# A change to a kernel

A Trainium2 kernel in raw Bass. Each change is traced through the code before it is run; then its result is given, and at the end why.

## The inputs

From the reference program:

~~~python
kernel_name = 'mk_cond_resid_d2_seqx_r8_217b00'
~~~

The reference program's inputs, by name, type and shape:

~~~text
x: float32 [32, 32, 512]
itok_Bx16_0_63: int32 [32, 16]
itok_B_207_1644: int32 [32]
itok_B_0_15: int32 [32]
L0_cond_Wq: float32 [4096, 512]
L0_cond_Wk: float32 [1024, 512]
L0_cond_Wv: float32 [1024, 512]
L0_cond_Wo: float32 [512, 4096]
L0_cond_q_norm_w: float32 [128]
L0_cond_k_norm_w: float32 [128]
L0_cond_k_cache: float32 [64, 32, 8, 128]
L0_cond_v_cache: float32 [64, 32, 8, 128]
L1_cond_weights: float32 [16, 32, 32]
~~~

## The kernel

This version passes the check below. Parts that the changes do not touch are left out, as marked.

~~~python
from contextlib import ExitStack
import numpy as np
import concourse.bass as bass
from concourse import mybir
F32 = mybir.dt.float32
F32R = mybir.dt.float32r
I32 = mybir.dt.int32
ALU = mybir.AluOpType
ACT = mybir.ActivationFunctionType
AX = mybir.AxisListType
P = 128
B, S, HID = 32, 32, 512
D, HQ, HK = 128, 32, 8
R = HQ // HK
PAGES, PSIZE, NPP = 64, 32, 16
# ... lines 16 to 19 left out
TOK = B * S
TILES = TOK // P
BT = P // S
KC = HID // P
NC_ = 512
CHUNKS = 2 * HK * D // NC_ + HQ * D // NC_
EPS = 1e-6
# ... lines 27 to 33 stand in the diff
MAGIC = 1.5 * 2.0 ** 23
PI2_A = 6.28125
PI2_B = float(np.float32(np.floor((2 * np.pi - PI2_A) * 2.0 ** 20) / 2.0 ** 20))
PI2_C = float(np.float32(2 * np.pi - PI2_A - PI2_B))
class Unit:
    def __init__(self, base, j):
        self.base, self.j = base, j
    def back(self, n):
        return Unit(self.base, self.j - n)
    def n(self, plus=0):
        return self.base + (self.j + plus)
    def static(self):
        return isinstance(self.base, int)
    def within(self, end):
        return not self.static() or 0 <= self.n() < end
    def slot(self, k):
        return self.j % k
def wait(eng, sem, value):
    if not isinstance(value, int) or value > 0:
        eng.wait_ge(sem, value)
def waits(eng, passed, pairs):
    for sem, v in pairs:
        wait(eng, sem, v)
    eng.sem_inc(passed, 1)
class Scope:
    def __init__(self, nc):
        self.nc, self.ctx = nc, ExitStack()
    def sb(self, name, shape, dt=F32):
        return self.ctx.enter_context(self.nc.sbuf_tensor(name, shape, dt))
    def ps(self, name, shape, dt=F32):
# ... lines 64 to 69 stand in the diff
        sb, sem = self.sb, self.sem
        self.ident = sb("ident", [P, P])
        self.q_scale = sb("q_scale", [P, UNITS])
        self.q_nscale = sb("q_nscale", [P, UNITS])
        self.table = sb("table", [1, B * NPP], I32)
        self.page_i = sb("page_i", [P, B * VCH], I32)
        self.slot_of_p = sb("slot_of_p", [P, 1])
        self.v_row = sb("v_row", [P, B * VCH], I32)
# ... lines 78 to 83 stand in the diff
        self.wo_raw = sb("wo_raw", [P, 2, R, HID])
# ... lines 85 to 90 stand in the diff
    return nc.values_load_multi_w_load_instructions(table[0:1, bass.ds(b * NPP, NPP)], engines=(mybir.EngineType.SP,),
                                                    min_val=0, max_val=PAGES - 1,
                                                    skip_runtime_bounds_check_because="a page number is below PAGES, and the DMA that uses it is checked")[1]
def gather_values(nc, sh, v_c, par, chunks):
    for c in chunks:
        nc.gpsimd.indirect_dma_start(sh.v_raw[:, par, c, :], None, v_c, bass.IndirectOffsetOnAxis(sh.row_now[:, par, c:c + 1], 0),
# ... lines 97 to 102 stand in the diff
    s = Scope(nc)
    sb, sem = s.sb, s.sem
    with s.ctx:
        def part(buf, at, n, shape, names):
# ... lines 107 to 111 left out
        TD, TH = TILES * D, TILES * D // 2
# ... lines 113 to 116 left out
        w_raw = sh.wo_raw
        w_hi = sb("w_hi", [P, 2, KC, NC_], F32R)
        w_lo = sb("w_lo", [P, 2, KC, NC_], F32R)
# ... lines 120 to 127 left out
        rope_c = part(v1, 0, 2 * TD, [2, TILES], "qtd")
        rope_s = part(v1, 2 * TD, 2 * TD, [2, TILES], "qtd")
        sq = part(spare, 0, 2 * NC_, [2], "sn")
        raw = part(spare, 2 * NC_, 2 * NC_, [2], "sn")
        m1 = part(spare, 4 * NC_, 2 * NC_, [2], "sn")
        m2 = part(spare, 6 * NC_, 2 * NC_, [2], "sn")
        rp = part(spare, 8 * NC_, 4 * NC_, [4], "sn")
        outb = part(spare, 12 * NC_, 4 * NC_, [4], "sn")
        page_f = sb("page_f", [P, B * VCH])
# ... lines 137 to 143 stand in the diff
        x_in, w0_in = [sem(f"x_in{k}") for k in range(KC)], [sem(f"w0_in{k}") for k in range(KC)]
        small_in, ident_in, page_cast = sem("small_in"), sem("ident_in"), sem("page_cast")
        w_in = [sem("w_in0"), sem("w_in1")]
        x_hi_done, x_split = sem("x_hi_done"), sem("x_split")
        w0_hi_done, w0_split = sem("w0_hi_done"), sem("w0_split")
        w_hi_done, w_split = sem("w_hi_done"), sem("w_split")
        tab, trig = sem("tab"), sem("trig")
        mm_done, qp_read, m1_done = sem("mm_done"), sem("qp_read"), sem("m1_done")
        sq_done = sem("sq_done")
# ... lines 153 to 160 stand in the diff
            if not u.static():
                return "q"
            return "v" if u.n() < KU else "k" if u.n() < 2 * KU else "q"
        def turned(u):
            return u.n(-KU)
        def run(eng, step, lag):
            pairs = NU // TRIP
# ... lines 168 to 177 left out
        def _(sp):
            for k in range(KC):
                sp.dma_start(x_raw[:, k, :], xT[:, k, :]).then_inc(x_in[k], 16)
                sp.dma_start(w_raw[:, 0, k, :], w_all[0][:, k, :]).then_inc(w0_in[k], 16)
            for bl in range(BT):
                src = seq_tile[bl * TILES:(bl + 1) * TILES].partition_broadcast(S)
                sp.dma_start(pos_i[bl * S:(bl + 1) * S, :], src).then_inc(small_in, 16)
# ... lines 185 to 196 left out
            def early_pages(u):
                b, n = (u.n() - TRIP) // 8, u.j % 8 * 2
                if n == 0:
                    if b == 0:
                        sp.wait_ge(sh.attn_in, ATTN_IN)
                        sp.wait_ge(x_split, KC)
# ... lines 203 to 205 left out
                for i in (n, n + 1):
                    sp.dma_start(sh.k_raw[:, b, i, :], kT[bass.ds(early_page[i], 1)].rearrange("o d c -> d (o c)")).then_inc(sh.k_in[b], 16)
            def step(u):
                if u.static() and TRIP <= u.n() < 2 * TRIP:
                    early_pages(u)
                if u.slot(TILES) == 2 and (not u.static() or u.n() // TILES + 2 < CHUNKS):
                    chunk = Unit(u.base // TILES, u.j // TILES)
                    slot = (u.j // TILES) % 2
                    if chunk.static() and chunk.n() == 0:
                        sp.wait_ge(w0_split, KC)
                    wait(sp, w_split, chunk.n())
                    sp.dma_start(w_raw[:, slot, :, :], w_all[bass.ds(chunk.n(2), 1)].rearrange("o p k n -> p (o k) n")).then_inc(w_in[slot], 16)
                v = u.back(2)
                if not v.within(NU):
                    return
                o = v.slot(4)
                wait(sp, t_evac, v.n(1))
                tile = v.j % TILES
                if kind(v) == "v":
                    chunk = v.n() // TILES
                    dst = v_f[tile * P:(tile + 1) * P, chunk * NC_:(chunk + 1) * NC_]
                    src = outb[:, o, :]
                else:
                    col = (v.base // TILES + (v.j // TILES - 2)) * P
# ... lines 230 to 238 stand in the diff
                if u.within(NU):
                    if u.slot(TILES) == 0:
                        wait(pe, w_split, u.base // TILES + u.j // TILES)
                    wait(pe, qp_read, u.n(-3))
                    tile, slot = u.j % TILES, (u.j // TILES) % 2
                    cols = slice(tile * P, (tile + 1) * P)
                    bank = QP[u.slot(4)]
                    for k in range(KC):
                        if u.static() and u.n() == 0:
                            pe.wait_ge(x_split, k + 1)
                            pe.wait_ge(w0_split, k + 1)
                        nc.tensor.matmul(bank[:, :], x_hi[:, k, cols], w_hi[:, slot, k, :], start=(k == 0), stop=False)
                        nc.tensor.matmul(bank[:, :], x_hi[:, k, cols], w_lo[:, slot, k, :], start=False, stop=False)
                        mm = nc.tensor.matmul(bank[:, :], x_lo[:, k, cols], w_hi[:, slot, k, :], start=False, stop=(k == KC - 1))
                    mm.then_inc(mm_done, 1)
                v = u.back(2)
                if v.within(NU) and kind(v) != "v":
                    if v.static() and v.n() == KU:
                        pe.wait_ge(ident_in, 16)
                    wait(pe, rp_done, turned(v) + 1)
                    wait(pe, t_evac, v.n(-3))
                    for h in range(4):
                        tr = nc.tensor.transpose(TP[v.slot(4)][:, h * P:(h + 1) * P], rp[:, v.slot(4), h * D:(h + 1) * D], ident[:, :])
                    tr.then_inc(t_done, 1)
            run(pe, step, 2)
        @block.scalar
        def _(act):
# ... lines 266 to 270 left out
            def step(u):
# ... lines 272 to 275 left out
                if u.within(NU):
                    bank = QP[u.slot(4)]
                    wait(act, mm_done, u.n(1))
                    if kind(u) == "v":
                        o = u.slot(4)
                        wait(act, out_sent[o], u.n(-o) * 4)
                        nc.scalar.copy(outb[:, o, :], bank[:, :]).then_inc(qp_read, 1)
                    else:
                        wait(act, ss_done, turned(u) - 1)
                        nc.scalar.activation(sq[:, u.slot(2), :], bank[:, :], ACT.Square).then_inc(sq_done, 1)
                        wait(act, m1_done, turned(u) - 1)
                        wait(act, m2_done, turned(u) - 1)
                        nc.scalar.copy(raw[:, u.slot(2), :], bank[:, :]).then_inc(qp_read, 1)
                v = u.back(2)
                if v.within(NU):
                    if kind(v) == "v":
                        wait(act, qp_read, v.n(1))
                        act.sem_inc(t_evac, 1)
                    else:
                        o = v.slot(4)
                        wait(act, t_done, turned(v) + 1)
                        wait(act, out_sent[o], v.n(-o) * 4)
# ... lines 298 to 303 stand in the diff
            nc.gpsimd.memset(minus_half[:, :], -0.5).then_inc(const_set, 1)
            pool.wait_ge(const_set, 1)
            def step(u):
                if kind(u) == "v":
                    return
                n, p2, qk = turned(u), u.slot(2), int(kind(u) == "k")
                tile = u.j % TILES
                wait(pool, qp_read, u.n(1))
                wait(pool, rp_done, n - 1)
                r, o = heads4(raw[:, p2, :]), heads4(m2[:, p2, :])
                for half in range(2):
                    a, c = half * 64, (1 - half) * 64
                    tt = nc.gpsimd.tensor_tensor(o[:, :, a:a + 64], r[:, :, c:c + 64],
                                                 rope_s[:, qk, tile:tile + 1, a:a + 64].to_broadcast([P, 4, 64]), ALU.mult)
                tt.then_inc(m2_done, 1)
                wait(pool, ms_done, n + 1)
                if qk:
                    rs = k_rs[:, p2, :]
                else:
                    rs = q_rs[:, tile, bass.ds((u.base // TILES + (u.j // TILES - 4)) * 4, 4)]
                nc.gpsimd.tensor_tensor(rs, ms[:, p2, :], minus_half[:, :], ALU.pow).then_inc(rs_done, 1)
# ... lines 325 to 328 left out
            gather_values(nc, sh, v_c, 0, range(VCH))
            run(pool, step, 0)
        @block.vector
        def _(dve):
            link = [0]
            def then(ins):
# ... lines 335 to 348 stand in the diff
                dve.wait_ge(w0_hi_done, k + 1)
                nc.vector.tensor_tensor(w_lo[:, 0, k, :], w_raw[:, 0, k, :], w_hi[:, 0, k, :].bitcast(F32), ALU.subtract).then_inc(w0_split, 1)
            dve.wait_ge(small_in, 16 * (BT + 4))
            then(nc.vector.tensor_copy(pos_f[:, :], pos_i[:, :]))
            then(nc.vector.tensor_scalar(pos_f[:, :], pos_f[:, :], sh.slot_of_p[:, :], None, ALU.add))
            then(nc.vector.tensor_tensor(ang[:, :, :], pos_f[:, :].unsqueeze(2).to_broadcast([P, TILES, D // 2]),
                                         inv[:, :].unsqueeze(1).to_broadcast([P, TILES, D // 2]), ALU.mult))
# ... lines 356 to 365 left out
            dve.wait_ge(sh.attn_in, ATTN_IN)
            nc.vector.tensor_scalar(page_f[:, :], sh.page_i[:, :], float(PSIZE), sh.slot_of_p[:, :], ALU.mult, ALU.add).then_inc(page_cast, 1)
            dve.wait_ge(page_cast, 1)
            nc.vector.tensor_copy(sh.v_row[:, :], page_f[:, :]).then_inc(sh.rows_done, 1)
            def rope_tables():
                dve.wait_ge(trig, 2)
                for qk in range(2):
# ... lines 373 to 375 left out
                    nc.vector.tensor_tensor(rope_c[:, qk, :, 64:128], cos_t[:, :, :], w2, ALU.mult)
                    nc.vector.scalar_tensor_tensor(rope_s[:, qk, :, 0:64], sin_t[:, :, :], -1.0, w2, ALU.mult, ALU.mult)
                    last = nc.vector.tensor_tensor(rope_s[:, qk, :, 64:128], sin_t[:, :, :], w1, ALU.mult)
                last.then_inc(tab, 1)
                dve.wait_ge(tab, 2)
            def step(u):
                if u.static() and u.n() == 6:
# ... lines 383 to 408 stand in the diff
                if qk:
                    nc.vector.tensor_tensor(m1[:, p2, :], m1[:, p2, :], m2[:, p2, :], ALU.add).then_inc(add_done, 1)
                    wait(dve, add_done, n + 1)
                    wait(dve, rs_done, n + 1)
                    nc.vector.tensor_tensor(heads4(rp[:, u.slot(4), :]), heads4(m1[:, p2, :]),
                                            k_rs[:, p2, :].unsqueeze(2).to_broadcast([P, 4, D]), ALU.mult).then_inc(rp_done, 1)
# ... lines 415 to 438 stand in the diff
        q_lo = sb("q_lo", [P, NS, P], F32R)
        seq_f = sb("seq_f", [P, B])
        mask = sb("mask", [P, 2, KEYS])
        score = sb("score", [P, 2, KEYS])
        prob = sb("prob", [P, NS, KEYS])
        pn = sb("pn", [P, 2, KEYS])
        top_s = sb("top_s", [P, NS])
        nbias = sb("nbias", [P, NS])
        total = sb("total", [P, NS])
        rtotal = sb("rtotal", [P, NS])
        pT = sb("pT", [P, 2, 5 * P])
        o_out = sb("o_out", [P, 2, HK * P])
        SP_ = [s.ps(f"scores{i}", [P, 2, 512]) for i in range(2)]
        TPa = s.ps("probsT", [P, 5 * P + 384])
# ... lines 453 to 465 stand in the diff
                step(Unit(0, j))
            with eng.Fori(1, looped) as trip:
                for j in range(TRIP):
                    step(Unit(trip * TRIP, j))
            for j in range(UNITS - looped * TRIP + lag):
                step(Unit(looped * TRIP, j))
        def batch(u):
            return (u.base // HK) + u.j // HK
        def trips(u, plus=1):
            return (u.base // TRIP) + (u.j // TRIP + plus)
# ... lines 476 to 519 stand in the diff
                if u.within(UNITS):
                    p2, p4 = u.slot(2), u.slot(NS)
                    wait(pe, klo_done, u.n(1))
                    wait(pe, khi_done, u.n(1))
                    wait(pe, qlo_done, u.n(1))
# ... lines 525 to 533 left out
                if v.within(UNITS):
# ... lines 535 to 538 left out
                    nc.tensor.transpose(TPa[0:S, 4 * P:5 * P], pn[:, v.slot(2), CACHED:KEYS], ident[:, :]).then_inc(pt_done, 1)
                w = u.back(4)
                if w.within(UNITS):
                    par, h = (w.j // HK) % 2, w.j % HK
                    hd = slice(h * D, (h + 1) * D)
                    if h == 0:
                        wait(pe, v_in[par], trips(w) * (16 * VCH))
                        wait(pe, vf_in[par], trips(w) * 16)
# ... lines 547 to 551 left out
                    nc.tensor.matmul(out, v_fresh[:, par, hd], pT[0:S, w.slot(2), 4 * P:5 * P], start=False, stop=True).then_inc(pv_done, 1)
            run(pe, step, 4)
        @block.scalar
        def _(act):
            def step(u):
                v = u.back(3)
                if v.within(UNITS):
                    wait(act, pt_done, v.n(1))
                    wait(act, pv_done, v.n(-1))
                    nc.scalar.copy(pT[:, v.slot(2), 0:4 * P], TPa[:, 0:4 * P])
                    nc.scalar.copy(pT[0:S, v.slot(2), 4 * P:5 * P], TPa[0:S, 4 * P:5 * P]).then_inc(pt_evac, 1)
                if u.within(UNITS):
                    wait(act, bias_done, u.n(1))
                    wait(act, pn_done, u.n(-3))
                    nc.scalar.activation(prob[:, u.slot(NS), :], score[:, u.slot(2), :], ACT.Exp,
                                         bias=nbias[:, u.slot(NS):u.slot(NS) + 1], scale=q_scale[:, bass.ds(u.n(), 1)],
                                         accum_out=total[:, u.slot(NS):u.slot(NS) + 1]).then_inc(exp_done, 1)
                w = u.back(4)
                if w.within(UNITS):
                    par, h = (w.j // HK) % 2, w.j % HK
                    if h == 0:
                        wait(act, o_sent[par], trips(w, 0) * 16)
                    wait(act, pv_done, w.n(1))
                    nc.scalar.copy(o_out[:, par, h * P:(h + 1) * P], OP[:, w.slot(2), 0:P]).then_inc(o_evac, 1)
            run(act, step, 4)
        @block.gpsimd
# ... lines 578 to 584 stand in the diff
                        wait(pool, pv_done, x.n())
# ... lines 586 to 592 stand in the diff
                    waits(pool, pool_passed, landed + [(s_done, u.n(-3)), (klo_done, u.n(-3))])
                    nc.gpsimd.tensor_scalar(k_hi[:, p4, :].rearrange("p (n c) -> p n c", c=PSIZE),
                                            k_raw[:, par, :, h * PSIZE:(h + 1) * PSIZE], 1.0, 1.0, ALU.mult, ALU.mult).then_inc(khi_done, 1)
                v = u.back(4)
                if v.within(UNITS):
                    waits(pool, pool_passed, [(rec_done, v.n(1)), (pt_done, v.n(-1))])
                    nc.gpsimd.tensor_scalar(pn[:, v.slot(2), :], prob[:, v.slot(NS), :], rtotal[:, v.slot(NS):v.slot(NS) + 1], 1.0,
                                            ALU.mult, ALU.mult).then_inc(pn_done, 1)
            run(pool, step, 4, straight_end=True)
        @block.vector
        def _(dve):
            dve.wait_ge(sh.attn_in, ATTN_IN)
            nc.vector.tensor_copy(seq_f[:, :], sh.seq_i[:, :]).then_inc(seq_cast, 1)
# ... lines 606 to 612 stand in the diff
                        wait(dve, q_in[par], trips(u) * 16)
                    wait(dve, s_done, u.n(-3))
                    nc.vector.tensor_copy(q_hi[:, p4, :], q_raw[:, par, h * P:(h + 1) * P]).then_inc(qhi_done, 1)
                    wait(dve, khi_done, u.n(1))
                    nc.vector.tensor_tensor(k_lo[:, p4, :].rearrange("p (n c) -> p n c", c=PSIZE),
                                            k_raw[:, par, :, h * PSIZE:(h + 1) * PSIZE],
                                            k_hi[:, p4, :].bitcast(F32).rearrange("p (n c) -> p n c", c=PSIZE), ALU.subtract).then_inc(klo_done, 1)
                    wait(dve, qhi_done, u.n(1))
                    nc.vector.tensor_tensor(q_lo[:, p4, :], q_raw[:, par, h * P:(h + 1) * P], q_hi[:, p4, :].bitcast(F32), ALU.subtract).then_inc(qlo_done, 1)
                v = u.back(2)
                if v.within(UNITS):
                    par, h, p4 = (v.j // HK) % 2, v.j % HK, v.slot(NS)
                    if h == 0:
                        wait(dve, max_done, v.n(-HK))
                        nc.vector.tensor_scalar(mask[:, par, 0:CACHED], sh.key[:, :], seq_f[:, bass.ds(batch(v), 1)], MASKED,
                                                ALU.is_ge, ALU.mult).then_inc(mask_done, 1)
# ... lines 629 to 634 left out
                    nc.vector.tensor_tensor(nbias[:, p4:p4 + 1], top_s[:, p4:p4 + 1], sh.q_nscale[:, bass.ds(v.n(), 1)], ALU.mult).then_inc(bias_done, 1)
                w = u.back(3)
                if w.within(UNITS):
                    p4 = w.slot(NS)
                    wait(dve, exp_done, w.n(1))
# ... lines 640 to 654 stand in the diff
        blocks = sb("blocks", [P, TILES, P])
        Y = [s.ps(f"Y{i}", [P, HID]) for i in range(TILES)]
        x_in, cond_in, zeroed, mix_in = sem("x_tok_in"), sem("cond_in"), sem("zeroed"), sem("mix_in")
        ohi_done, whi_done, parts_done, tile_done = sem("ohi_done"), sem("whi_done"), sem("parts_done"), sem("tile_done")
        res_done, mix_done, y_done, stored = sem("res_done"), sem("mixed"), sem("y_done"), sem("stored")
        def run(eng, step):
            for j in range(2 * R):
                step(Unit(0, j))
            with eng.Fori(1, HK // 2) as trip:
                for j in range(2 * R):
                    step(Unit(trip * (2 * R), j))
        block = s.ctx.enter_context(nc.Block())
        @block.sync
        def _(sp):
            def load(par, g, before):
# ... lines 670 to 675 stand in the diff
            sp.wait_ge(zeroed, 1)
            for b in range(B):
                c = sp.value_load(cond_sb[0:1, b:b + 1], min_val=0, max_val=15)
                q = (b % BT) * S
                sp.dma_start(blocks[q:q + S, b // BT, q:q + S], mix[bass.ds(c, 1)].rearrange("o c d -> c (o d)")).then_inc(mix_in, 16)
            with sp.Fori(1, HK // 2) as trip:
# ... lines 682 to 692 left out
        def _(dve):
            def step(u):
                par, r, p2 = (u.j // R) % 2, u.j % R, u.slot(2)
                if r == 0:
# ... lines 697 to 710 stand in the diff
                if t < TILES:
                    dve.wait_ge(tile_done, (HQ - 1) * TILES + t + 1)
                    nc.vector.tensor_tensor(x_sb[:, t, :], x_sb[:, t, :], Y[t][:, :], ALU.add).then_inc(res_done, 1)
                if t >= 2:
                    dve.wait_ge(mix_done, t - 1)
                    nc.vector.tensor_tensor(y_sb[:, t - 2, :], x_sb[:, t - 2, :], Y[t - 2][:, :], ALU.add).then_inc(y_done, 1)
        @block.tensor
        def _(pe):
# ... lines 719 to 730 stand in the diff
                pe.wait_ge(res_done, t + 1)
                nc.tensor.matmul(Y[t][:, :], blocks[:, t, :], x_sb[:, t, :], start=True, stop=True).then_inc(mix_done, 1)
def program(nc, xT, x_tok, w_all, woT, seq, seq_tile, pages, page_of_chunk, cond, q_w, k_w, kT, v_c, mix, inv_freq, sidx, iota, eye, out):
    kq_f = nc.dram_tensor("kq_fresh", [B, D, HK * S + HK * P], F32).ap()
    v_f = nc.dram_tensor("v_fresh_all", [B, S, HK * D], F32).ap()
    o_f = nc.dram_tensor("heads_out", [B, D, HK * P], F32).ap()
# ... lines 737 to 744 stand in the diff
    a = {k: np.asarray(v) for k, v in inputs.items()}
    cont = np.ascontiguousarray
    x = a["x"].reshape(TOK, HID)
    w_all = np.concatenate([a["L0_cond_Wv"], a["L0_cond_Wk"], a["L0_cond_Wq"]], axis=0)
    half = np.arange(0, D, 2, dtype=np.float32) / np.float32(D)
    arrays = {
        "xT": cont(x.T.reshape(KC, P, TOK).transpose(1, 0, 2)),
# ... lines 752 to 775 left out
~~~

## The check

Each version is built for the chip and then run in the instruction-level simulator with its race detector on. The run must end, and the outputs must be finite and agree with the reference within bounds. A version can fail by a data race, a semaphore race, a deadlock, NaN or inf, wrong values, a read of memory that it has not written, or a refusal by the build. The simulator fills memory that was never written with NaN and refuses most reads of bytes that still belong to an earlier tile. The race detector takes semaphore waits and drains, with what follows from them, as order. Queue order serves between TensorE's matmuls and transposes, except in the row-tile case below; on another engine it does not order a compute instruction's write after an earlier compute instruction's read, whatever the distance. It also counts as data races, when nothing orders them, two engines on one PSUM bank and 32-partition quadrant, reads included; two matmuls from different row tiles of one tiling mode into one bank and quadrant; and two Pool instructions in which different Q7 cores both read or both write the same 16 partitions, the cores being counted from each operand's start partition. A wait on an engine's compute instruction covers its earlier compute instructions. Most reads of SBUF or PSUM bytes last written under another tensor's name are refused, padding included.

## Change 1, to the kernel above

~~~diff
--- before.py
+++ after.py
@@ -27,7 +27,10 @@
 SCALE = 1.0 / float(np.sqrt(D))
 MASKED = -1e30
 UNITS = B * HK
+HI_AT = (1, 3, 4, 5)
+LO_AT = (2, 4, 5, 6)
 GATHER_LAG = 6
+GATHER_AT = (1, 3, 5, 6)
 ATTN_IN = 16 * (3 + BT)
 VCH = CACHED // P
 TRIP = 16
@@ -64,6 +67,13 @@
         return self.ctx.enter_context(self.nc.psum_tensor(name, shape, dt))
     def sem(self, name):
         return self.ctx.enter_context(self.nc.semaphore(name))
+class Split(Scope):
+    def __init__(self, nc):
+        super().__init__(nc)
+        self.o_hi = self.sb("o_hi_even", [P, TOK], F32R)
+        self.o_lo = self.sb("o_lo_even", [P, TOK], F32R)
+        self.w_hi = self.sb("wo_hi_even", [P, HID], F32R)
+        self.w_lo = self.sb("wo_lo_even", [P, HID], F32R)
 class Shared(Scope):
     def __init__(self, nc):
         super().__init__(nc)
@@ -78,6 +88,9 @@
         self.row_now = sb("row_now", [P, 2, VCH], I32)
         self.seq_i = sb("seq_i", [P, B], I32)
         self.key = sb("key", [P, CACHED])
+        self.q_rs = sb("q_rs", [P, TILES, HQ])
+        self.q_raw = sb("q_raw", [P, 2, HK * P])
+        self.v_fresh = sb("v_fresh", [S, 2, HK * D])
         self.k_raw = sb("k_raw", [P, 2, NPG, HK * PSIZE])
         self.v_raw = sb("v_raw", [P, 2, VCH, HK * D])
         self.o_raw = sb("o_raw", [P, 2, B, R * S])
@@ -85,6 +98,10 @@
         self.attn_in, self.rows_done, self.row_set = sem("attn_in"), sem("rows_done"), sem("row_set")
         self.k_in = [sem("k_in0"), sem("k_in1")]
         self.v_in = [sem("v_in0"), sem("v_in1")]
+        self.q_in = [sem("q_in0"), sem("q_in1")]
+        self.vf_in = [sem("vf_in0"), sem("vf_in1")]
+        self.kqv_sent = [sem(f"kqv_sent{i}") for i in range(4)]
+        self.o_sent = [sem("o_sent0"), sem("o_sent1")]
         self.o_in = [sem("o_in0"), sem("o_in1")]
         self.wo_in = [sem("wo_in0"), sem("wo_in1")]
 def page_numbers(nc, table, b):
@@ -97,6 +114,19 @@
                                      bounds_check=PAGES * PSIZE - 1).then_inc(sh.v_in[par], 16)
 def place_rows(nc, sh, b, par):
     nc.gpsimd.tensor_copy(sh.row_now[:, par, :], sh.v_row[:, bass.ds(b * VCH, VCH)]).then_inc(sh.row_set, 1)
+def split_views(hi, lo, src, first, last):
+    b = slice(first, last)
+    return hi.rearrange("p (b s) -> p b s", s=S)[:, b, :], lo.rearrange("p (b s) -> p b s", s=S)[:, b, :], src[:, b, :]
+def load_heads(nc, sh, o_f, first, last):
+    for par in range(2):
+        nc.sync.wait_ge(sh.o_sent[par], 16 * last // 2)
+    for g in range(2):
+        nc.sync.dma_start(sh.o_raw[:, g, first:last, :], o_f[first:last, :, g * P:(g + 1) * P].rearrange("b d c -> d b c")).then_inc(sh.o_in[g], 16)
+def load_fresh(nc, sh, kq_f, par, b):
+    nc.sync.dma_start(sh.q_raw[:, par, :], kq_f[bass.ds(b, 1), :, HK * S:].rearrange("o d c -> d (o c)")).then_inc(sh.q_in[par], 16)
+    nc.sync.dma_start(sh.k_raw[:, par, NPP, :], kq_f[bass.ds(b, 1), :, 0:HK * S].rearrange("o d c -> d (o c)")).then_inc(sh.k_in[par], 16)
+def load_fresh_v(nc, sh, v_f, par, b):
+    nc.sync.dma_start(sh.v_fresh[:, par, :], v_f[bass.ds(b, 1)].rearrange("o s c -> s (o c)")).then_inc(sh.vf_in[par], 16)
 def heads4(ap):
     return ap.rearrange("p (h d) -> p h d", d=D)
 def project(nc, sh, xT, w_all, seq_tile, seq, inv_freq, sidx, q_w, k_w, pages, page_of_chunk, kT, v_c, iota, ident_d, kq_f, v_f):
@@ -137,7 +167,7 @@
         ss = sb("ss", [P, 2, 4])
         ms = sb("ms", [P, 2, 4])
         k_rs = sb("k_rs", [P, 2, 4])
-        q_rs = sb("q_rs", [P, TILES, HQ])
+        q_rs = sh.q_rs
         minus_half = sb("minus_half", [P, 4])
         QP = [s.ps(f"QP{i}", [P, NC_]) for i in range(4)]
         TP = [s.ps(f"TP{i}", [P, NC_]) for i in range(4)]
@@ -153,8 +183,8 @@
         ss_done, ms_done, rs_done = sem("ss_done"), sem("ms_done"), sem("rs_done")
         m2_done, add_done, rp_done = sem("m2_done"), sem("add_done"), sem("rp_done")
         t_done, t_evac = sem("t_done"), sem("t_evac")
-        out_sent = [sem(f"out_sent{i}") for i in range(4)]
-        const_set, table_step, scale_moved = sem("const_set"), sem("table_step"), sem("scale_moved")
+        out_sent = sh.kqv_sent
+        const_set, table_step = sem("const_set"), sem("table_step")
         KU = 2 * TILES
         NU = CHUNKS * TILES
         def kind(u):
@@ -230,9 +260,12 @@
                     dst = kq_f[tile * BT:(tile + 1) * BT, :, bass.ds(col, P)].rearrange("b d c -> d b c")
                     src = outb[:, o, :].rearrange("p (b c) -> p b c", b=BT)
                 sp.dma_start(dst, src).then_inc(out_sent[o], 16)
+                if v.static() and v.n() == NU - TILES + 3:
+                    sp.wait_ge(out_sent[0], 16 * ((NU - TILES) // 4 + 1))
+                    for b in range(2):
+                        load_fresh(nc, sh, kq_f, b, b)
+                        load_fresh_v(nc, sh, v_f.rearrange("(b s) c -> b s c", s=S), b, b)
             run(sp, step, 2)
-            for o in range(4):
-                sp.wait_ge(out_sent[o], 16 * NU // 4)
         @block.tensor
         def _(pe):
             def step(u):
@@ -298,6 +331,12 @@
                         dst = outb[:, o, :].rearrange("p (b r s) -> p r b s", b=BT, r=4)
                         src = TP[v.slot(4)][:, :].rearrange("p (r b s) -> p r b s", b=BT, r=4)
                         nc.scalar.copy(dst, src).then_inc(t_evac, 1)
+                nxt, tile = Unit(u.base // TILES, u.j // TILES + 1), u.j % TILES
+                if tile in HI_AT and (not nxt.static() or nxt.n() < CHUNKS):
+                    slot, k = nxt.j % 2, HI_AT.index(tile)
+                    if k == 0:
+                        wait(act, w_in[slot], (nxt.base // 2 + (nxt.j // 2 + slot)) * 16)
+                    nc.scalar.copy(w_hi[:, slot, k, :], w_raw[:, slot, k, :]).then_inc(w_hi_done, 1)
             run(act, step, 2)
         @block.gpsimd
         def _(pool):
@@ -335,14 +374,6 @@
                 link[0] += 1
                 ins.then_inc(table_step, 1)
                 dve.wait_ge(table_step, link[0])
-            def split_w_piece(slot, k, part, chunk):
-                if part == 0:
-                    nc.vector.tensor_copy(w_hi[:, slot, k, :], w_raw[:, slot, k, :]).then_inc(w_hi_done, 1)
-                else:
-                    wait(dve, w_hi_done, chunk.n(-1) * KC + (k + 1))
-                    ins = nc.vector.tensor_tensor(w_lo[:, slot, k, :], w_raw[:, slot, k, :], w_hi[:, slot, k, :].bitcast(F32), ALU.subtract)
-                    if k == KC - 1:
-                        ins.then_inc(w_split, 1)
             for k in range(KC):
                 dve.wait_ge(x_hi_done, k + 1)
                 nc.vector.tensor_tensor(x_lo[:, k, :], x_raw[:, k, :], x_hi[:, k, :].bitcast(F32), ALU.subtract).then_inc(x_split, 1)
@@ -383,26 +414,24 @@
                     rope_tables()
                 p2, tile = u.slot(2), u.j % TILES
                 nxt = Unit(u.base // TILES, u.j // TILES + 1)
-                if not nxt.static() or nxt.n() < CHUNKS:
-                    slot = (u.j // TILES + 1) % 2
-                    if tile == 0:
-                        wait(dve, w_in[slot], (nxt.base // 2 + (nxt.j // 2 + slot)) * 16)
-                        wait(dve, mm_done, u.n())
-                    for piece in {0: (0,), TILES - 2: (TILES - 2, TILES - 1), TILES - 1: ()}.get(tile, (tile,)):
-                        split_w_piece(slot, piece // 2, piece % 2, nxt)
-                if kind(u) != "v":
-                    n, qk = turned(u), int(kind(u) == "k")
-                    wait(dve, qp_read, u.n(1))
-                    wait(dve, rp_done, n - 1)
-                    nc.vector.tensor_tensor(heads4(m1[:, p2, :]), heads4(raw[:, p2, :]),
-                                            rope_c[:, qk, tile:tile + 1, :].to_broadcast([P, 4, D]), ALU.mult).then_inc(m1_done, 1)
+                if tile in LO_AT and (not nxt.static() or nxt.n() < CHUNKS):
+                    slot, k = nxt.j % 2, LO_AT.index(tile)
+                    wait(dve, w_hi_done, nxt.n(-1) * KC + (k + 1))
+                    ins = nc.vector.tensor_tensor(w_lo[:, slot, k, :], w_raw[:, slot, k, :], w_hi[:, slot, k, :].bitcast(F32), ALU.subtract)
+                    if k == KC - 1:
+                        ins.then_inc(w_split, 1)
                 if kind(u) == "v":
                     return
+                n, qk = turned(u), int(kind(u) == "k")
                 wait(dve, sq_done, n + 1)
                 wait(dve, rs_done, n - 1)
                 nc.vector.reduce_sum(ss[:, p2, :], heads4(sq[:, p2, :]), AX.X).then_inc(ss_done, 1)
                 wait(dve, ss_done, n + 1)
                 nc.vector.tensor_scalar(ms[:, p2, :], ss[:, p2, :], 1.0 / D, EPS, ALU.mult, ALU.add).then_inc(ms_done, 1)
+                wait(dve, qp_read, u.n(1))
+                wait(dve, rp_done, n - 1)
+                nc.vector.tensor_tensor(heads4(m1[:, p2, :]), heads4(raw[:, p2, :]),
+                                        rope_c[:, qk, tile:tile + 1, :].to_broadcast([P, 4, D]), ALU.mult).then_inc(m1_done, 1)
                 wait(dve, m2_done, n + 1)
                 wait(dve, m1_done, n + 1)
                 wait(dve, t_done, n - 3)
@@ -415,24 +444,14 @@
                 else:
                     nc.vector.tensor_tensor(rp[:, u.slot(4), :], m1[:, p2, :], m2[:, p2, :], ALU.add).then_inc(rp_done, 1)
             run(dve, step, 0)
-            dve.wait_ge(rs_done, (CHUNKS - 2) * TILES)
-            qs = sh.q_scale[:, :].rearrange("p (t b k) -> p t b k", b=BT, k=HK)
-            qr = q_rs[:, :, :].rearrange("p t (k r) -> p t k r", r=R)
-            for bl in range(BT):
-                for r in range(R):
-                    last = nc.vector.tensor_scalar(qs[r * S:(r + 1) * S, :, bl, :], qr[bl * S:(bl + 1) * S, :, :, r], SCALE, None, ALU.mult)
-            last.then_inc(scale_moved, 1)
-            dve.wait_ge(scale_moved, 1)
-            nc.vector.tensor_scalar(sh.q_nscale[:, :], sh.q_scale[:, :], -1.0, None, ALU.mult)
-def attend(nc, sh, kT, v_c, kq_f, v_f, o_f, woT):
+def attend(nc, sh, even, kT, v_c, kq_f, v_f, o_f, woT):
     s = Scope(nc)
     sb, sem = s.sb, s.sem
     with s.ctx:
         NS = 4
         k_raw, v_raw, ident, q_scale = sh.k_raw, sh.v_raw, sh.ident, sh.q_scale
         k_in, v_in = sh.k_in, sh.v_in
-        v_fresh = sb("v_fresh", [S, 2, HK * D])
-        q_raw = sb("q_raw", [P, 2, HK * P])
+        v_fresh, q_raw = sh.v_fresh, sh.q_raw
         k_hi = sb("k_hi", [P, NS, KEYS], F32R)
         k_lo = sb("k_lo", [P, NS, KEYS], F32R)
         q_hi = sb("q_hi", [P, NS, P], F32R)
@@ -453,13 +472,12 @@
         OP = s.ps("outT", [P, 2, 512])
         seq_cast, mask_zero = sem("seq_cast"), sem("mask_zero")
         pool_passed, dve_passed = sem("pool_passed"), sem("dve_passed")
-        vf_in = [sem("vf_in0"), sem("vf_in1")]
-        q_in = [sem("q_in0"), sem("q_in1")]
+        vf_in, q_in, o_sent = sh.vf_in, sh.q_in, sh.o_sent
+        scale_moved, first_split = sem("scale_moved"), sem("first_split")
         khi_done, klo_done, qhi_done, qlo_done = sem("khi_done"), sem("klo_done"), sem("qhi_done"), sem("qlo_done")
         s_done, mask_done, max_done, bias_done = sem("s_done"), sem("mask_done"), sem("max_done"), sem("bias_done")
         exp_done, rec_done, pn_done = sem("exp_done"), sem("rec_done"), sem("pn_done")
         pt_done, pt_evac, pv_done, o_evac = sem("pt_done"), sem("pt_evac"), sem("pv_done"), sem("o_evac")
-        o_sent = [sem("o_sent0"), sem("o_sent1")]
         def run(eng, step, lag, straight_end=False):
             looped = UNITS // TRIP - straight_end
             for j in range(TRIP):
@@ -476,44 +494,32 @@
         block = s.ctx.enter_context(nc.Block())
         @block.sync
         def _(sp):
-            def load_fresh(par, b, before):
-                wait(sp, qlo_done, before)
-                sp.dma_start(q_raw[:, par, :], kq_f[bass.ds(b, 1), :, HK * S:].rearrange("o d c -> d (o c)")).then_inc(q_in[par], 16)
-                sp.wait_ge(sh.attn_in, ATTN_IN)
-                wait(sp, khi_done, before)
-                wait(sp, klo_done, before)
-                sp.dma_start(k_raw[:, par, NPP, :], kq_f[bass.ds(b, 1), :, 0:HK * S].rearrange("o d c -> d (o c)")).then_inc(k_in[par], 16)
-            def load_fresh_v(par, b, before):
-                wait(sp, pv_done, before)
-                sp.dma_start(v_fresh[:, par, :], v_f[bass.ds(b, 1)].rearrange("o s c -> s (o c)")).then_inc(vf_in[par], 16)
             def load_pages(par, page):
                 for n in range(NPP):
                     sp.dma_start(k_raw[:, par, n, :], kT[bass.ds(page[n], 1)].rearrange("o d c -> d (o c)")).then_inc(k_in[par], 16)
             def store(par, b, done):
                 wait(sp, o_evac, done)
                 sp.dma_start(o_f[bass.ds(b, 1)].rearrange("o d c -> d (o c)"), o_out[:, par, :]).then_inc(o_sent[par], 16)
-            def load_heads(first, last):
-                for par in range(2):
-                    sp.wait_ge(o_sent[par], 16 * last // 2)
-                for g in range(2):
-                    sp.dma_start(sh.o_raw[:, g, first:last, :], o_f[first:last, :, g * P:(g + 1) * P].rearrange("b d c -> d b c")).then_inc(sh.o_in[g], 16)
-            for par in range(2):
-                load_fresh(par, par, 0)
-                load_fresh_v(par, par, 0)
             for g in range(2):
                 sp.dma_start(sh.wo_raw[:, g, :, :], woT[g].rearrange("r p n -> p r n")).then_inc(sh.wo_in[g], 16)
+            for o in range(4):
+                sp.wait_ge(sh.kqv_sent[o], 16 * CHUNKS * TILES // 4)
             with sp.Fori(1, UNITS // TRIP) as trip:
                 for par in range(2):
                     b, before = trip * 2 + par, trip * TRIP + (par - 1) * HK
                     page = page_numbers(nc, sh.table, b)
-                    load_fresh(par, b, before)
+                    sp.wait_ge(sh.attn_in, ATTN_IN)
+                    wait(sp, qlo_done, before)
+                    wait(sp, khi_done, before)
+                    wait(sp, klo_done, before)
+                    load_fresh(nc, sh, kq_f, par, b)
                     load_pages(par, page)
-                    load_fresh_v(par, b, before)
+                    wait(sp, pv_done, before)
+                    load_fresh_v(nc, sh, v_f, par, b)
                     store(par, trip * 2 + (par - 2), before)
-            load_heads(0, B - 2)
+            load_heads(nc, sh, o_f, 0, B - 2)
             for par in range(2):
                 store(par, B - 2 + par, UNITS + (par - 1) * HK)
-            load_heads(B - 2, B)
         @block.tensor
         def _(pe):
             def step(u):
@@ -578,7 +584,7 @@
         def _(pool):
             def step(u):
                 x = u.back(GATHER_LAG)
-                if x.within(UNITS - HK) and x.j % HK <= VCH:
+                if x.within(UNITS - HK) and x.j % HK in (0,) + GATHER_AT:
                     h, par = x.j % HK, (x.j // HK + 1) % 2
                     b = batch(x) + 1
                     if h == 0:
@@ -586,7 +592,7 @@
                         place_rows(nc, sh, b, par)
                     else:
                         waits(pool, pool_passed, [(sh.row_set, b + 1), (pv_done, x.n(-h))])
-                        gather_values(nc, sh, v_c, par, (h - 1,))
+                        gather_values(nc, sh, v_c, par, (GATHER_AT.index(h),))
                 if u.within(UNITS):
                     par, h, p4 = (u.j // HK) % 2, u.j % HK, u.slot(NS)
                     landed = [(k_in[par], trips(u) * (16 * NPG))] if h == 0 else []
@@ -606,7 +612,19 @@
             nc.vector.memset(mask[:, :, CACHED:KEYS], 0.0).then_inc(mask_zero, 1)
             dve.wait_ge(seq_cast, 1)
             dve.wait_ge(mask_zero, 1)
-            def step(u):
+            def move_scales():
+                qs = q_scale[:, :].rearrange("p (t b k) -> p t b k", b=BT, k=HK)
+                qr = sh.q_rs[:, :, :].rearrange("p t (k r) -> p t k r", r=R)
+                for bl in range(BT):
+                    for r in range(R):
+                        last = nc.vector.tensor_scalar(qs[r * S:(r + 1) * S, :, bl, :], qr[bl * S:(bl + 1) * S, :, :, r], SCALE, None, ALU.mult)
+                last.then_inc(scale_moved, 1)
+                dve.wait_ge(scale_moved, 1)
+                nc.vector.tensor_scalar(sh.q_nscale[:, :], q_scale[:, :], -1.0, None, ALU.mult).then_inc(scale_moved, 1)
+                dve.wait_ge(scale_moved, 2)
+            def step(u):
+                if u.static() and u.n() == 1:
+                    move_scales()
                 if u.within(UNITS):
                     par, h, p4 = (u.j // HK) % 2, u.j % HK, u.slot(NS)
                     if h == 0:
@@ -640,15 +658,24 @@
                     wait(dve, pn_done, w.n(-3))
                     nc.vector.reciprocal(rtotal[:, p4:p4 + 1], total[:, p4:p4 + 1]).then_inc(rec_done, 1)
             run(dve, step, 3)
-def finish(nc, sh, x_tok, woT, cond, mix, o_f, out):
+            dve.wait_ge(sh.wo_in[0], 16)
+            nc.vector.tensor_copy(even.w_hi[:, :], sh.wo_raw[:, 0, 0, :]).then_inc(first_split, 1)
+            dve.wait_ge(sh.o_in[0], 16)
+            o_hi, o_lo, o_src = split_views(even.o_hi, even.o_lo, sh.o_raw[:, 0, :, 0:S], 0, B - 2)
+            nc.vector.tensor_copy(o_hi, o_src).then_inc(first_split, 1)
+            dve.wait_ge(first_split, 1)
+            nc.vector.tensor_tensor(even.w_lo[:, :], sh.wo_raw[:, 0, 0, :], even.w_hi[:, :].bitcast(F32), ALU.subtract)
+            dve.wait_ge(first_split, 2)
+            nc.vector.tensor_tensor(o_lo, o_src, o_hi.bitcast(F32), ALU.subtract)
+def finish(nc, sh, even, x_tok, woT, cond, mix, o_f, out):
     s = Scope(nc)
     sb, sem = s.sb, s.sem
     with s.ctx:
         o_raw, w_raw, o_in, w_in = sh.o_raw, sh.wo_raw, sh.o_in, sh.wo_in
-        o_hi = sb("o_hi", [P, 2, TOK], F32R)
-        o_lo = sb("o_lo", [P, 2, TOK], F32R)
-        w_hi = sb("wo_hi", [P, 2, HID], F32R)
-        w_lo = sb("wo_lo", [P, 2, HID], F32R)
+        o_hi = [even.o_hi, sb("o_hi_odd", [P, TOK], F32R)]
+        o_lo = [even.o_lo, sb("o_lo_odd", [P, TOK], F32R)]
+        w_hi = [even.w_hi, sb("wo_hi_odd", [P, HID], F32R)]
+        w_lo = [even.w_lo, sb("wo_lo_odd", [P, HID], F32R)]
         x_sb = sb("x_sb", [P, TILES, HID])
         y_sb = sb("y_sb", [P, TILES, HID])
         cond_sb = sb("cond_sb", [1, B], I32)
@@ -670,6 +697,7 @@
                 wait(sp, parts_done, before)
                 sp.dma_start(o_raw[:, par, :, :], o_f[:, :, bass.ds(g * P, P)].rearrange("b d c -> d b c")).then_inc(o_in[par], 16)
                 sp.dma_start(w_raw[:, par, :, :], woT[bass.ds(g, 1)].rearrange("o r p n -> p (o r) n")).then_inc(w_in[par], 16)
+            load_heads(nc, sh, o_f, B - 2, B)
             sp.dma_start(cond_sb[:, :], cond).then_inc(cond_in, 16)
             sp.dma_start(x_sb[:, :, :], x_tok.rearrange("(t p) n -> p t n", p=P)).then_inc(x_in, 16)
             sp.wait_ge(cond_in, 16)
@@ -697,14 +725,16 @@
                     wait(dve, o_in[par], (u.base // (2 * R)) * 16 + 32)
                     wait(dve, w_in[par], (u.base // (2 * R)) * 16 + 16)
                 wait(dve, tile_done, u.n(-1) * TILES)
-                src = o_raw[:, par, :, r * S:(r + 1) * S]
-                nc.vector.tensor_copy(w_hi[:, p2, :], w_raw[:, par, r, :]).then_inc(whi_done, 1)
-                nc.vector.tensor_copy(o_hi[:, p2, :].rearrange("p (b s) -> p b s", s=S), src).then_inc(ohi_done, 1)
-                wait(dve, whi_done, u.n(1))
-                nc.vector.tensor_tensor(w_lo[:, p2, :], w_raw[:, par, r, :], w_hi[:, p2, :].bitcast(F32), ALU.subtract)
+                first = u.static() and u.n() == 0
+                hi, lo, src = split_views(o_hi[p2], o_lo[p2], o_raw[:, par, :, r * S:(r + 1) * S], B - 2 if first else 0, B)
+                if not first:
+                    nc.vector.tensor_copy(w_hi[p2][:, :], w_raw[:, par, r, :]).then_inc(whi_done, 1)
+                nc.vector.tensor_copy(hi, src).then_inc(ohi_done, 1)
+                if not first:
+                    wait(dve, whi_done, u.n())
+                    nc.vector.tensor_tensor(w_lo[p2][:, :], w_raw[:, par, r, :], w_hi[p2][:, :].bitcast(F32), ALU.subtract)
                 wait(dve, ohi_done, u.n(1))
-                nc.vector.tensor_tensor(o_lo[:, p2, :].rearrange("p (b s) -> p b s", s=S), src,
-                                        o_hi[:, p2, :].bitcast(F32).rearrange("p (b s) -> p b s", s=S), ALU.subtract).then_inc(parts_done, 1)
+                nc.vector.tensor_tensor(lo, src, hi.bitcast(F32), ALU.subtract).then_inc(parts_done, 1)
             run(dve, step)
             dve.wait_ge(x_in, 16)
             for t in range(TILES + 2):
@@ -719,12 +749,15 @@
             def step(u):
                 p2 = u.slot(2)
                 first = u.static() and u.n() == 0
-                wait(pe, parts_done, u.n(1))
+                if not first:
+                    wait(pe, parts_done, u.n(1))
                 for t in range(TILES):
                     cols = slice(t * P, (t + 1) * P)
-                    nc.tensor.matmul(Y[t][:, :], o_hi[:, p2, cols], w_hi[:, p2, :], start=first, stop=False, skip_group_check=True)
-                    nc.tensor.matmul(Y[t][:, :], o_hi[:, p2, cols], w_lo[:, p2, :], start=False, stop=False, skip_group_check=True)
-                    nc.tensor.matmul(Y[t][:, :], o_lo[:, p2, cols], w_hi[:, p2, :], start=False, stop=True, skip_group_check=True).then_inc(tile_done, 1)
+                    if first and t == TILES - 1:
+                        pe.wait_ge(parts_done, 1)
+                    nc.tensor.matmul(Y[t][:, :], o_hi[p2][:, cols], w_hi[p2][:, :], start=first, stop=False, skip_group_check=True)
+                    nc.tensor.matmul(Y[t][:, :], o_hi[p2][:, cols], w_lo[p2][:, :], start=False, stop=False, skip_group_check=True)
+                    nc.tensor.matmul(Y[t][:, :], o_lo[p2][:, cols], w_hi[p2][:, :], start=False, stop=True, skip_group_check=True).then_inc(tile_done, 1)
             run(pe, step)
             pe.wait_ge(mix_in, 16 * B)
             for t in range(TILES):
@@ -737,8 +770,10 @@
     sh = Shared(nc)
     with sh.ctx:
         project(nc, sh, xT, w_all, seq_tile, seq, inv_freq, sidx, q_w, k_w, pages, page_of_chunk, kT, v_c, iota, eye, kq_f, v_f.rearrange("b s c -> (b s) c"))
-        attend(nc, sh, kT, v_c, kq_f, v_f, o_f, woT)
-        finish(nc, sh, x_tok, woT, cond, mix, o_f, out)
+        even = Split(nc)
+        with even.ctx:
+            attend(nc, sh, even, kT, v_c, kq_f, v_f, o_f, woT)
+            finish(nc, sh, even, x_tok, woT, cond, mix, o_f, out)
 def kernel(**inputs):
     import concourse.bacc as _bacc
     from concourse.bass_utils import run_bass_kernel_spmd as _run
~~~

### Trace

1. Hunks in order.
- Constants: `HI_AT`, `LO_AT`, `GATHER_AT`.
- New class `Split`: four F32R buffers. `Shared` gains `q_rs`, `q_raw`, `v_fresh` and the semaphores `q_in`, `vf_in`, `kqv_sent`, `o_sent`.
- Helpers: `split_views`, `load_heads`, `load_fresh`, `load_fresh_v`.
- `project`: uses `sh.q_rs`; `out_sent` becomes `sh.kqv_sent`; batches 0 and 1 are loaded at unit 91; the closing `out_sent` waits go.
- ACT now writes `w_hi`, DVE writes `w_lo`; the `m1` multiply moves later; the scale move leaves `project`.
- `attend`: SP waits are reordered, `load_heads(B - 2, B)` is removed, gathers are respaced, `move_scales` is added, and the first head is split at the end of DVE.
- `finish`: odd buffers are separate, `load_heads(B - 2, B)` arrives on SP, and unit 0 handles two batches. `program` nests `even`.

2. Weight split. Is a `w_hi` slot overwritten under matmuls? For chunk c, ACT writes from tile 1 of chunk c-1, after `wait(act, mm_done, u.n(1))`, a count of 8(c-1)+2. That includes every matmul of chunk c-2. For chunk 1, DVE waits for `w_hi_done` 1, 2, 3, 4; for chunk 11, for 41 to 44. ACT produces these at tiles 1, 3, 4, 5 and DVE uses them at 2, 4, 5, 6. The `w_in` counts are 1 for chunks 1 and 2. `w_split` after k=3 follows all four pairs, so PE and the reload of `w_raw` remain ordered.

3. Could the same-step meeting at tiles 4 and 5 deadlock? ACT's part of step u needs `ss_done`, `m1_done` and `m2_done` from u-1 or before and the transpose of u-2, nothing from DVE's step u. The moved `m1` still waits for `qp_read` and `rp_done`, and ACT's later `m1_done` wait is satisfied by the preceding DVE step. No cycle appears.

4. Early fresh loads. TILES=8, CHUNKS=12, NU=96. At v=91, slot-0 stores issued are 0, 4, ..., 88: 23 of them, and the wait is 16*(88//4+1)=368. Batches 0 and 1 lie in tile 0, units 0, 8, ..., 88, all in slot 0. The next slot-0 store, 92, is issued later, so no later increment can fill the count. `q_in` and `vf_in` reach 16, matching `trips(u) * 16`; `k_in` gets its seventeenth load. Other batches are loaded after `kqv_sent` reaches 384 in every slot. The pending stores read `outb` in `spare`, whose lines are left out; SP waits for them before `load_heads`.

5. Scales and gathers. `move_scales` runs at unit 1; the first `nbias` is at step 2, after `scale_moved` 2, and Exp follows `bias_done`. `GATHER_AT` gives indices 0 to 3. Its last gather is at Pool step 8b+12, the step in which PE first uses batch b+1; it waits for only `pv_done` 8b, so PE does not block it.

6. SBUF in `attend`, in bytes. Shared: ident 512, scales 2048, table 2048, page_i 512, slot_of_p up to 32, v_row 512, row_now 32, seq_i 128, key 2048, q_rs 1024, q_raw 8192, v_fresh 8192, k_raw 34816, v_raw 32768, o_raw 32768, wo_raw 16384: 142016. `Split` adds 12288: 154304. `attend` adds about 56.8K, for roughly 211,100. The Trainium skill leaves about 208 KiB after the descriptor scratch, so this fits. The total for `project` cannot be formed from the printed lines.

7. The first head. `o_hi`, `o_lo` cover batches 0 to 29 after `o_in[0]` reaches 16; unit 0 in `finish` fills columns 960:1024, only tile 7, for which PE waits `parts_done` 1. `whi_done` at unit 1 is `u.n()`=1. The unsignalled `w_lo` and `o_lo` rest on the block boundary for engine work.

8. DMAs that cross from `attend` into `finish`. The last SP lines in `attend` are the stores of batches 30 and 31 from `o_out`. Formerly `load_heads(B - 2, B)` followed in the same block, with `sp.wait_ge(o_sent[par], 16 * last // 2)` =256, so both stores were complete before `o_out` was released. Does any other line in `attend` wait for 256? ACT's `trips(w, 0) * 16` for batches 30 and 31 asks for 240; `load_heads(0, B - 2)` asks for 240. None does. `o_out` is local to `attend`, so its bytes are freed with two reads possibly in flight.

9. Which `finish` tensor gets those bytes? Offsets from 154304, if scopes allocate in order. In `attend`: k_hi and k_lo to 17408, q_hi/q_lo to 21504, seq_f 21632, mask 25984, score 30336, prob 39040, pn 43392, four small tensors to 43456 (43520 if padded to 32), pT to 48576 (48640). `o_out[:, 0]` is then 48576 to 52672. In `finish`: odd buffers to 12288, x_sb 28672, y_sb 45056, cond_sb 45184, `blocks` 45184 to 49280. `blocks` overlaps about 700 bytes of `o_out[:, 0]`, the source of batch 30's store.

10. Does something order the zeroing of `blocks` after that store? Its issuing line is left out, but `sp.wait_ge(zeroed, 1)` shows it is awaited by SP. The left-out line is unchanged, and previously `o_sent` was local to `attend`, so it cannot name that semaphore. The new `load_heads` wait blocks only SP's own later work: `cond_sb`, `x_sb`, the `mix` loads. A drain of the engines says nothing about the completion of SP's DMAs; the Trainium skill's DMA page makes the full completion semaphore the ordering a kernel author has. The write over a still-unawaited DMA read stays unordered.

11. Weighing: the pipeline changes, counts and early loads close. The remaining fault is the removed `o_sent` wait at the end of `attend`: a DMA reading `o_out` against the clearing of `blocks`. It depends on in-order address reuse, with the clearing instruction itself unseen. An ordering-based detector would report it whatever the timing. The forecast is a data race.

Verdict before the run: it fails with a data race (chance of passing: 27 in 100).

### Result

The version failed with a data race.

~~~text
RaceCondition: Single-core race (core 0)
WRITE(blocks) without proper synchronization with prior op READ(o_out) that updates o_sent0 to 256, but this WRITE only waited on o_sent0 >= 240. The prior op is SDMA packets on HWDGE queue of SP (qSPDynamicHW) engines 0,1,2,3,4,5,6,7,8,9,10,11,12,13,14,15 (#773 on engine 0).
Prior Instruction I-4097 :  SP DMACopy wait:S[o_evac]>=248 out=[dt.float32@heads_out_set+3932160:[[1024, 128], [1, 1024]]] in=[dt.float32@o_out_set:[[2048, 128], [1, 1024]]] queue=qSPDynamicHW mode=Copy oob_is_err=True cce_op=AluOpType.bypass single_packet=False ant_dge_precooked=True  update:S[o_sent0]+=16
Current Instruction I-7097 :  PL Memset out=[dt.float32@blocks_set:[[1024, 128], [1, 1024]]] mode=Const constant=0  update:S[zeroed]++1
~~~

## Trying a fix

Steps 8 to 10 found this: the `o_out` read raises `o_sent0` to 256, the Pool memset of `blocks` follows only 240. A repair must order or separate them; allocating `blocks` before `x_sb` separates them and keeps the load in `finish`, without another wait or more space.

~~~diff
--- before.py
+++ after.py
@@ -677,8 +677,8 @@
         w_hi = [even.w_hi, sb("wo_hi_odd", [P, HID], F32R)]
         w_lo = [even.w_lo, sb("wo_lo_odd", [P, HID], F32R)]
+        blocks = sb("blocks", [P, TILES, P])
         x_sb = sb("x_sb", [P, TILES, HID])
         y_sb = sb("y_sb", [P, TILES, HID])
         cond_sb = sb("cond_sb", [1, B], I32)
-        blocks = sb("blocks", [P, TILES, P])
         Y = [s.ps(f"Y{i}", [P, HID]) for i in range(TILES)]
         x_in, cond_in, zeroed, mix_in = sem("x_tok_in"), sem("cond_in"), sem("zeroed"), sem("mix_in")
~~~

`blocks` moves to offsets 12288 to 16384, far below `o_out` near 48576. The end of `y_sb` and `cond_sb` now overlap `o_out`: SP loads `cond_sb` after both counts of 256, and DVE writes `y_sb` after `o_in`, which follows them. The space total stays the same. The risks are the assumed address order and a later fault in `finish` that this race hid; both look smaller than the evidence for a pass. Chance of passing: 86 in 100.

The patched version passed the check.

The run reports no race with `blocks` placed before `x_sb`; the patched version was not run on a chip. By the counted offsets it cures the fault: the tensors that now share bytes with `o_out` are written only behind the 256 waits. It gives up no overlap or part of the change, but it holds only while scopes allocate in order and nothing unordered takes that end. The addresses were not printed, and no hunk was tested alone.

## Why change 1 failed

The rule comes from the message, and the Trainium skill's DMA page agrees: only the full completion count shows that a transfer is done, so an engine may write again the bytes that a DMA reads once it is behind that count. Before the change, the 256 wait inside `load_heads(B - 2, B)` kept `attend` open until both last stores had read `o_out`. On a chip the memset could zero bytes that the store has yet to read (not run), so the checker is not merely strict.

The trace in hindsight. The forecast was right, and steps 8 to 10 decided it. Step 9's offsets recount: `o_out` from 48576 (48640 padded) against `blocks` to 49280, an overlap of 704 or 640 bytes. That rested on in-order allocation, an assumption on which the patch relies too; the pass of the patched version agrees with it.

Step 5, "waits for only `pv_done` 8b": the line also waits for `(sh.row_set, b + 1)`. Step 10, "blocks only SP's own later work": DVE's first unit in `finish` needs `o_in[0]` at 32, so it waits too; the memset does not. The patch uses this for `y_sb`.

Step 2's `w_in` "counts are 1" holds in loads only: the semaphore waits there are for 16. Step 10's clearing line was left out; the message shows the Pool memset. Step 4 left the last `outb` stores open; the patched version keeps those lines, which settles them for the simulator only.

To carry over. When a load with its semaphore wait moves from one allocation scope into the next, check whether that wait was also the last one covering DMAs that still read or write the first scope's buffers, and which new tensor takes those bytes.
